# A change to a kernel

A Trainium2 kernel in raw Bass. Each change is traced through the code before it is run; then its result is given, and at the end why.

## The inputs

The reference program's inputs, by name, type and shape:

~~~text
x: float32 [3327, 256]
adj: float32 [3327, 3327]
L0_gnn_W: float32 [256, 256]
L0_gnn_b: float32 [256]
L0_ffn_gate_w: float32 [256, 8]
L0_ffn_gate_b: float32 [8]
L0_ffn_w1: float32 [8, 256, 1024]
L0_ffn_b1: float32 [8, 1024]
L0_ffn_w2: float32 [8, 1024, 256]
L0_ffn_b2: float32 [8, 256]
L1_gnn_W: float32 [256, 256]
L1_gnn_b: float32 [256]
L1_ffn_ln1_g: float32 [256]
L1_ffn_ln1_b: float32 [256]
L1_ffn_ln2_g: float32 [256]
L1_ffn_ln2_b: float32 [256]
L1_ffn_wq: float32 [256, 256]
L1_ffn_bq: float32 [256]
L1_ffn_wk: float32 [256, 256]
L1_ffn_bk: float32 [256]
L1_ffn_wv: float32 [256, 256]
L1_ffn_bv: float32 [256]
L1_ffn_wo: float32 [256, 256]
L1_ffn_bo: float32 [256]
L1_ffn_router_w: float32 [256, 8]
L1_ffn_router_b: float32 [8]
L1_ffn_w1: float32 [8, 256, 1024]
L1_ffn_b1: float32 [8, 1024]
L1_ffn_w2: float32 [8, 1024, 256]
L1_ffn_b2: float32 [8, 256]
~~~

## The kernel

This version passes the check below. Parts that the changes do not touch are left out, as marked.

~~~python
import numpy as np
from contextlib import ExitStack
import concourse.bass as bass
from concourse import mybir
F32 = mybir.dt.float32
F32R = mybir.dt.float32r
BF16 = mybir.dt.bfloat16
I32 = mybir.dt.int32
ALU = mybir.AluOpType
ACT = mybir.ActivationFunctionType
AX = mybir.AxisListType
ds = bass.ds
TOKENS, D, HID, EXPERTS, HEADS = 3327, 256, 1024, 8, 8
P = 128
DK = D // HEADS
NT = -(-TOKENS // P)
NP = NT * P
KT = D // P
HT = HID // P
LAST = TOKENS - (NT - 1) * P
CHUNK = 256
NCH = NP // CHUNK
# ... lines 23 to 25 left out
HG = HEADS // 4
# ... lines 27 to 47 left out
def constants(nc, m, t, s):
# ... lines 49 to 53 left out
    with nc.sbuf_tensor(named("adj_rows"), [P, ROW_RING, NP], F32) as adj_rows, \
# ... lines 55 to 58 left out
        def _(pool):
# ... lines 60 to 70 left out
            c.inc(pool.affine_select(out=m.real[:], in_=m.ones[:, 0:NT], compare_op=ALU.is_gt, fill=0.0,
                                     base=TOKENS, pattern=[[-P, NT]], channel_multiplier=-1))
# ... lines 73 to 121 left out
        def sb(name, shape):
            return self.stack.enter_context(self.nc.sbuf_tensor(named("bn_" + name), shape, F32))
# ... lines 124 to 160 left out
def inverse_roots(nc, m, s):
    guard, rooted = s("guarded"), s("rooted")
    with nc.sbuf_tensor(named("deg_tmp"), [P, 4, NT], F32) as tmp, nc.Block() as block:
# ... lines 164 to 217 left out
def transposed_products(nc, m, s, src, products, take_act, take_dve, n_psum, affine=None, tail_sp=None, on_pool=None):
    turned, copied, multiplied = s("turned"), s("copied"), s("multiplied")
    act_took, dve_took = s("act_took"), s("dve_took")
    with nc.sbuf_tensor(named("xt"), [P, 2, KT, P], F32) as xt, nc.psum_tensor(named("ps_turn"), [P, 2, 512], F32) as ps_turn, \
            nc.psum_tensor(named("ps_prod"), [P, 2, n_psum, 512], F32) as ps, nc.Block() as block:
        @block.tensor
        def _(pe):
            def turn(k):
                if k >= 2:
                    pe.wait_ge(copied, k - 1)
                for j in range(KT):
                    last = pe.transpose(ps_turn[:, k % 2, j * P:(j + 1) * P], src[:, k, j * P:(j + 1) * P], m.ident[:])
# ... lines 230 to 242 left out
        def _(act):
            def copy(k):
# ... lines 245 to 247 left out
                for j in range(KT):
                    if affine:
                        last = act.activation(xt[:, k % 2, j, :], ps_turn[:, k % 2, j * P:(j + 1) * P], ACT.Identity,
                                              bias=affine[1][:, j:j + 1], scale=affine[0][:, j:j + 1])
                if not affine:
                    last = act.activation(xt[:, k % 2].rearrange("p j n -> p (j n)"), ps_turn[:, k % 2, 0:D], ACT.Copy)
# ... lines 254 to 275 left out
RCHUNK = 512
PIECE = 2
PIECES = NT // PIECE
PIECE_RING = 4
RAW_RING = 6
def graph_layer(nc, m, t, s, w, dis, bias, relu, slots, chunks):
    widths = [min(RCHUNK, NP - c * RCHUNK) for c in range(-(-NP // RCHUNK))]
    jobs = [(c, pc) for c in range(len(widths)) for pc in range(PIECES)]
# ... lines 284 to 288 left out
    hi_made, lo_made, used = s("hi_made"), s("lo_made"), s("pieces_used")
    evacuated, multiplied, taken, chain = s("sums_evacuated"), s("rows_multiplied"), s("rows_taken"), s("rows_added")
    zero_made, cleared = s("zero_made"), s("slots_cleared")
    m.pool_dma.append(cleared)
    with ExitStack() as ctx:
        def sb(name, shape, dt=F32):
            return ctx.enter_context(nc.sbuf_tensor(named(name), shape, dt))
# ... lines 296 to 300 left out
        sums, tmp = sb("gnn_sums", [P, 2, KT, RCHUNK]), sb("gnn_tmp", [P, 2, D])
        zeros = sb("zeros", [P, ZERO_COLS])
        acc = ctx.enter_context(nc.psum_tensor(named("ps_acc"), [P, 2, KT, RCHUNK], F32))
        ps = ctx.enter_context(nc.psum_tensor(named("ps_gnn"), [P, RCHUNK // P, 512], F32))
        block = ctx.enter_context(nc.Block())
        @block.gpsimd
        def _(pool):
            pool.memset(zeros[:], 0.0).then_inc(zero_made, 1)
            pool.wait_ge(zero_made, 1)
            cols = chunks * CHUNK // P * D
# ... lines 311 to 346 left out
        def _(pe):
            def rows_times_w(c):
                pe.wait_ge(evacuated, c + 1)
                for i in range(widths[c] // P):
                    if c:
                        pe.wait_ge(taken, first_row_tile[c - 1] + i + 1)
                    for j in range(KT):
                        last = pe.matmul(ps[:, i, 0:D], sums[:, c % 2, j, i * P:(i + 1) * P], w[:, j, :],
                                         start=j == 0, stop=j == KT - 1)
                    last.then_inc(multiplied, 1)
            for g, (c, pc) in enumerate(jobs):
# ... lines 358 to 364 left out
                for a in range(PIECE):
                    k = PIECE * pc + a
                    at = slice(a * n, (a + 1) * n)
                    for j in range(KT):
                        cols = slice(j * P, (j + 1) * P)
# ... lines 370 to 372 left out
                        last = pe.matmul(out, y_lo[:, k, cols], hi[:, g % PIECE_RING, at], start=False, stop=k == NT - 1)
# ... lines 374 to 378 left out
        def _(dve):
# ... lines 380 to 388 left out
            def take(c):
                for i in range(widths[c] // P):
                    k = first_row_tile[c] + i
                    dve.wait_ge(multiplied, k + 1)
                    if k >= 2:
                        dve.wait_ge(chain, k - 1)
                    dve.scalar_tensor_tensor(tmp[:, k % 2, :], ps[:, i, 0:D], dis[:, k:k + 1], bias,
                                             ALU.mult, ALU.add).then_inc(taken, 1)
                    dve.wait_ge(taken, k + 1)
                    if relu:
                        dve.scalar_tensor_tensor(m.x[:, k, :], tmp[:, k % 2, :], 0.0, m.x[:, k, :], ALU.max, ALU.add).then_inc(chain, 1)
                    else:
                        dve.tensor_tensor(m.x[:, k, :], tmp[:, k % 2, :], m.x[:, k, :], ALU.add).then_inc(chain, 1)
# ... lines 402 to 419 left out
def mixture_routes(nc, m, s, bias, top, capacity, chunks, slot_sets, weights, idle_pool=None):
    c_act, c_dve, c_pe = s("route_exp"), s("route_dve"), s("route_sums")
    with ExitStack() as ctx:
        def sb(name, shape, dt=F32):
            return ctx.enter_context(nc.sbuf_tensor(named("rt_" + name), shape, dt))
# ... lines 425 to 428 left out
        steps, full = sb("steps", [P, EXPERTS, NCH]), sb("full", [P, EXPERTS])
        ends, base = sb("ends", [P, EXPERTS + 1]), sb("base", [P, EXPERTS])
# ... lines 431 to 433 left out
        ps = ctx.enter_context(nc.psum_tensor(named("ps_rank"), [P, 2, 512], F32))
# ... lines 435 to 521 left out
        def _(pe):
            for r in range(rounds):
                pe.wait_ge(c_dve, mask_at[r])
                flat = mask[:].rearrange("p t e -> p (t e)")
# ... lines 526 to 537 left out
def expert_layers(nc, m, t, s, layer, chunks, slots, results):
# ... lines 539 to 546 left out
    TT = CHUNK // P
    W = KT * HID
    PAIRS = HT // 2
    with ExitStack() as ctx:
        def sb(name, shape, dt=F32):
            return ctx.enter_context(nc.sbuf_tensor(named("ex_" + name), shape, dt))
        w, w_hi, w_lo = sb("w", [P, 2, 2, W]), sb("w_hi", [P, 2, 2, W], F32R), sb("w_lo", [P, 2, 2, W], F32R)
        b1, b2 = sb("b1", [P, 2, HT]), sb("b2", [P, 2, D])
        rows = sb("rows", [P, 2, TT, D])
# ... lines 556 to 558 left out
        ps_t = ctx.enter_context(nc.psum_tensor(named("ps_ex_t"), [P, KT, 512], F32))
        ps_h = ctx.enter_context(nc.psum_tensor(named("ps_ex_h"), [P, 4, 512], F32))
        ps_o = ctx.enter_context(nc.psum_tensor(named("ps_ex_o"), [P, TT, 512], F32))
# ... lines 562 to 581 left out
        def arrived(eng, n, k):
            eng.wait_ge(loaded[k], n * 24 + (48 - 24 * k))
        @block.tensor
        def _(pe):
            def turn(n, k):
                arrived(pe, n, k)
                for a in range(TT):
                    for j in range(KT):
                        last = pe.transpose(ps_t[:, j, a * P:(a + 1) * P], rows[:, k, a, j * P:(j + 1) * P], m.ident[:])
                last.then_inc(turned, 1)
# ... lines 592 to 596 left out
            def one(n, k, has_next):
                pe.wait_ge(rows_lo, n + 1)
                pe.wait_ge(weights_lo, n * 2 + 5)
                for h in range(HT):
                    pe.wait_ge(gelu_made, n * HT + (h + 1))
                    for j in range(KT):
                        at = slice(j * HID + h * P, j * HID + (h + 1) * P)
                        last = three(ps_h[:, h % 4, 0:CHUNK], w_hi[:, k, 0, at], w_lo[:, k, 0, at],
                                     rt_hi[:, j, :], rt_lo[:, j, :], j == 0, j == KT - 1)
                    last.then_inc(hidden_ps, 1)
                if has_next:
                    turn(n + 1, 1 - k)
                pe.wait_ge(out_made, n + 2)
                pe.wait_ge(hidden_lo, n * PAIRS + 2 * PAIRS)
                pe.wait_ge(weights_lo, n * 2 + 6)
                for a in range(TT):
                    for h in range(HT):
                        at, rows_at = slice(h * D, (h + 1) * D), slice(a * P, (a + 1) * P)
                        last = three(ps_o[:, a, 0:D], hid_hi[:, h, rows_at], hid_lo[:, h, rows_at],
                                     w_hi[:, k, 1, at], w_lo[:, k, 1, at], h == 0, h == HT - 1)
                last.then_inc(out_ps, 1)
            each_chunk(pe, one)
        @block.scalar
        def _(act):
            act.sem_inc(gelu_made, 4)
            def prepare(n, k):
                act.wait_ge(turned, n + 1)
                act.activation(rt_hi[:], ps_t[:, :, 0:CHUNK], ACT.Copy).then_inc(rows_hi, 1)
                arrived(act, n, k)
                for layer in range(2):
                    act.activation(w_hi[:, k, layer, :], w[:, k, layer, :], ACT.Copy).then_inc(weights_hi, 1)
            prepare(0, 0)
            def one(n, k, has_next):
                act.wait_ge(bias_loaded[k], n * 16 + (32 - 16 * k))
                for h in range(HT):
                    act.wait_ge(hidden_ps, n * HT + (h + 1))
                    if h % 2 == 0:
                        act.wait_ge(hidden_lo, n * PAIRS + (h // 2 + 1))
                    act.activation(hid[:, h, :], ps_h[:, h % 4, 0:CHUNK], ACT.Gelu, bias=b1[:, k, h:h + 1]).then_inc(gelu_made, 1)
                if has_next:
                    prepare(n + 1, 1 - k)
            each_chunk(act, one)
        @block.vector
        def _(dve):
            dve.sem_inc(out_ps, 1)
            dve.sem_inc(out_made, 2)
            dve.sem_inc(hidden_lo, PAIRS)
            dve.sem_inc(weights_lo, 4)
            def prepare(n, k):
                dve.wait_ge(rows_hi, n + 1)
                dve.tensor_tensor(rt_lo[:], ps_t[:, :, 0:CHUNK], rt_hi[:].bitcast(F32), ALU.subtract).then_inc(rows_lo, 1)
# ... lines 648 to 652 left out
            def one(n, k, has_next):
                dve.wait_ge(out_ps, n + 1)
                for q in range(PAIRS):
                    two = slice(2 * q, 2 * q + 2)
                    dve.wait_ge(gelu_made, n * HT + (2 * q + 6))
                    dve.tensor_copy(hid_hi[:, two, :], hid[:, two, :]).then_inc(hidden_hi, 1)
                    dve.wait_ge(hidden_hi, n * PAIRS + (q + 1))
                    dve.tensor_tensor(hid_lo[:, two, :], hid[:, two, :], hid_hi[:, two, :].bitcast(F32), ALU.subtract).then_inc(hidden_lo, 1)
                if has_next:
                    prepare(n + 1, 1 - k)
                dve.wait_ge(bias_loaded[k], n * 16 + (32 - 16 * k))
                dve.wait_ge(out_ps, n + 2)
                dve.wait_ge(res_free, n + 1)
                dve.tensor_tensor(res[:, k], ps_o[:, :, 0:D], b2[:, k, :].rearrange("p (a d) -> p a d", a=1).broadcast_to([P, TT, D]),
                                  ALU.add).then_inc(out_made, 1)
            each_chunk(dve, one)
            dve.wait_ge(out_made, chunks + 2)
        @block.gpsimd
        def _(pool):
            pool.sem_inc(res_free, 2)
            with pool.Fori(0, chunks // 2) as i:
                for k in range(2):
                    n = i * 2 + k
                    pool.wait_ge(out_made, n + 3)
                    pool.dma_start(results[ds(i * 2 * CHUNK + k * CHUNK, CHUNK), :].rearrange("(a p) d -> p a d", p=P),
                                   res[:, k]).then_inc(stored[k], 16)
                    pool.wait_ge(stored[k], i * 16 + 16)
                    pool.sem_inc(res_free, 1)
def mixture_gather(nc, m, s, results, gets, weights, x):
    RING = 4
    come = [s(f"row_come{k}") for k in range(RING)]
    added = s("row_added")
    with nc.sbuf_tensor(named("got"), [P, RING, D], F32) as got, nc.Block() as block:
        jobs = [(k, c) for k in range(NT) for c in range(len(gets))]
        @block.gpsimd
        def _(pool):
            for n, (k, c) in enumerate(jobs):
                if n >= RING:
                    pool.wait_ge(added, n - RING + 1)
                pool.indirect_dma_start(out=got[:, n % RING, :], out_offset=None, in_=results,
                                        in_offset=bass.IndirectOffsetOnAxis(gets[c][:, k:k + 1], 0)).then_inc(come[n % RING], 16)
        @block.vector
        def _(dve):
            for n, (k, c) in enumerate(jobs):
                dve.wait_ge(come[n % RING], 16 * (n // RING) + 16)
                if n:
                    dve.wait_ge(added, n)
                dve.scalar_tensor_tensor(x[:, k, :], got[:, n % RING, :], weights[c][:, k:k + 1], x[:, k, :],
                                         ALU.mult, ALU.add).then_inc(added, 1)
            dve.wait_ge(added, len(jobs))
def gate_logits(nc, m, s, src, w):
    def products(pe, xt, ps):
        for j in range(KT):
            last = pe.matmul(ps[:, 0, 0:EXPERTS], xt[:, j, :], w[:, j, :], start=j == 0, stop=j == KT - 1)
        return last
    def take_act(act, k, ps, took):
        act.activation(m.logits[:, k, :], ps[:, 0, 0:EXPERTS], ACT.Copy).then_inc(took, 1)
    def take_dve(dve, k, ps, act_took, took):
        dve.sem_inc(took, 1)
# ... lines 712 to 715 left out
        def sb(name, shape, dt=F32):
            return ctx.enter_context(nc.sbuf_tensor(f"mx{layer}_" + name, shape, dt))
# ... lines 718 to 722 left out
        expert_layers(nc, m, t, s, layer, chunks, slots, results)
        mixture_gather(nc, m, s, results, [get for _, get in slot_sets], weights, x)
def project(nc, m, t, s):
    loaded, kept, bias_added = s("qkv_loaded"), [s("qk_kept0"), s("qk_kept1")], s("bias_added")
    G = 2 * HG
    with nc.sbuf_tensor(named("wqk"), [P, 2, KT, D], F32) as wqk, nc.sbuf_tensor(named("wv"), [P, KT, D], F32) as wv, \
            nc.sbuf_tensor(named("qk_hi"), [P, 2, G, P], F32R) as hi, nc.sbuf_tensor(named("qk_lo"), [P, 2, G, P], F32R) as lo:
        with nc.Block() as block:
            @block.sync
            def _(sp):
                sp.dma_start(wqk[:, 0], t["wq"]).then_inc(loaded, 16)
                sp.dma_start(wqk[:, 1], t["wk"]).then_inc(loaded, 16)
                sp.dma_start(wv[:], t["wv"]).then_inc(loaded, 16)
                sp.wait_ge(loaded, 48)
        def products(pe, xt, ps):
            for g in range(G):
                for j in range(KT):
                    pe.matmul(ps[:, 0, g * P:(g + 1) * P], wqk[:, g // HG, j, g % HG * P:(g % HG + 1) * P], xt[:, j, :],
                              start=j == 0, stop=j == KT - 1)
            for j in range(KT):
                last = pe.matmul(ps[:, 1, 0:D], xt[:, j, :], wv[:, j, :], start=j == 0, stop=j == KT - 1)
            return last
        def take_act(act, k, ps, took):
            if k >= 2:
                act.wait_ge(kept[k % 2], k // 2 * 32)
            for g in range(G):
                last = act.activation(hi[:, k % 2, g, :], ps[:, 0, g * P:(g + 1) * P], ACT.Identity,
                                      bias=m.cols[:, 4 + g:5 + g])
            last.then_inc(took, 1)
        def take_dve(dve, k, ps, act_took, took):
            dve.tensor_tensor(m.xhat[:, k, :], ps[:, 1, 0:D], m.rows[:, 4, :], ALU.add)
            dve.wait_ge(act_took, k + 1)
            for g in range(G):
                last = dve.scalar_tensor_tensor(lo[:, k % 2, g, :], ps[:, 0, g * P:(g + 1) * P], m.cols[:, 4 + g:5 + g],
                                                hi[:, k % 2, g, :].bitcast(F32), ALU.add, ALU.subtract)
            last.then_inc(took, 1)
        def store(sp, act_took, dve_took):
            for k in range(NT):
                sp.wait_ge(act_took, k + 1)
                sp.wait_ge(dve_took, k + 1)
                for n, part in enumerate((hi, lo)):
                    sp.dma_start(m.qk[n, :, :, k * P:(k + 1) * P].rearrange("g p n -> p g n"),
                                 part[:, k % 2].bitcast(F32)).then_inc(kept[k % 2], 16)
            for k in range(2):
                sp.wait_ge(kept[k], 16 * NT)
        def add_output_bias(pool):
            pool.tensor_tensor(m.x[:], m.x[:], m.rows[:, 5:6, :].broadcast_to([P, NT, D]), ALU.add).then_inc(bias_added, 1)
            pool.wait_ge(bias_added, 1)
        transposed_products(nc, m, s, m.xhat, products, take_act, take_dve, 2,
                            affine=(m.cols[:, 0:2], m.cols[:, 2:4]), tail_sp=store, on_pool=add_output_bias)
# ... lines 773 to 1036 stand in the diff
    project(nc, m, t, s)
    attend(nc, m, t, s)
def second_mixture(nc, m, t, s):
    normalise(nc, m, s, m.x, m.xhat)
    scaled, loaded, added = s("ln2_scaled"), s("x_back"), s("back_added")
    with nc.sbuf_tensor(named("x_back"), [P, NT, D], F32) as back, nc.Block() as block:
        @block.sync
        def _(sp):
            sp.dma_start(back[:].rearrange("p t d -> p (t d)"), m.x_kept).then_inc(loaded, 16)
        @block.gpsimd
        def _(pool):
            pool.wait_ge(loaded, 16)
            pool.tensor_tensor(m.x[:], m.x[:], back[:], ALU.add).then_inc(added, 1)
            pool.wait_ge(added, 1)
        @block.vector
        def _(dve):
            dve.tensor_tensor(m.xhat[:], m.xhat[:], m.rows[:, 2:3, :].broadcast_to([P, NT, D]), ALU.mult).then_inc(scaled, 1)
            dve.wait_ge(scaled, 1)
            dve.tensor_tensor(m.xhat[:], m.xhat[:], m.rows[:, 3:4, :].broadcast_to([P, NT, D]), ALU.add).then_inc(scaled, 1)
            dve.wait_ge(scaled, 2)
    mixture(nc, m, t, s, 1, m.xhat, m.router, m.bias8[:, 1, :], CAPACITY, MOE1_CHUNKS, m.slots1, m.results1, m.x)
class Memory:
    def __init__(self, nc, ctx):
        def sb(name, shape, dt=F32):
            return ctx.enter_context(nc.sbuf_tensor("k_" + name, shape, dt))
        def dram(name, shape):
            return nc.dram_tensor(name, shape, F32).ap()
        self.pool_dma = []
        self.x, self.xhat = sb("x", [P, NT, D]), sb("xhat", [P, NT, D])
        self.ident, self.ident_b = sb("ident", [P, P]), sb("ident_b", [P, P], BF16)
        self.ones, self.before = sb("ones", [P, P]), sb("before", [P, P])
        self.real, self.token, self.token_f = sb("real", [P, NT]), sb("token", [P, NT], I32), sb("token_f", [P, NT])
        self.iota, self.falling = sb("iota", [P, 64]), sb("falling", [P, EXPERTS])
        self.multiples = sb("multiples", [P, NCH])
        self.deg, self.dis0, self.dis1 = sb("deg", [P, NT]), sb("dis0", [P, NT]), sb("dis1", [P, NT])
        self.mean, self.rs = sb("mean", [P, NT]), sb("rs", [P, NT])
        self.wg0, self.wg1 = sb("wg0", [P, KT, D]), sb("wg1", [P, KT, D])
        self.gate, self.router = sb("gate", [P, KT, EXPERTS]), sb("router", [P, KT, EXPERTS])
        self.rows, self.cols = sb("rows", [P, N_ROWS, D]), sb("cols", [P, N_COLS])
        self.bias8, self.logits = sb("bias8", [P, 2, EXPERTS]), sb("logits", [P, NT, EXPERTS])
        self.owner = sb("owner", [P, 64], I32)
        self.slots0 = dram("slots0", [MOE0_CHUNKS * CHUNK + TOP_K * NP, D])
        self.slots1 = dram("slots1", [MOE1_CHUNKS * CHUNK + NP, D])
        self.results0, self.results1 = dram("results0", [MOE0_CHUNKS * CHUNK, D]), dram("results1", [MOE1_CHUNKS * CHUNK, D])
        self.x_kept, self.qk = dram("x_kept", [P, NT * D]), dram("qk_parts", [2, 2 * HG, P, NP])
def program(nc, t, out, phases="gnn0 moe0 gnn1 att moe1"):
    NAMES.clear()
    with ExitStack() as ctx:
        used = [0]
        def stage():
            taken = []
            def sem(name):
                used[0] += 1
                taken.append(nc.alloc_semaphore(f"{name}_{used[0]}"))
# ... lines 1091 to 1093 left out
        first, s = stage()
        constants(nc, m, t, s)
        inverse_roots(nc, m, s)
        if "gnn0" in phases:
            graph_layer(nc, m, t, s, m.wg0, m.dis0, m.rows[:, 0, :], False, m.slots0, MOE0_CHUNKS)
        if "moe0" in phases:
            _, s = stage()
            normalise(nc, m, s, m.x, m.xhat)
            mixture(nc, m, t, s, 0, m.xhat, m.gate, m.bias8[:, 0, :], None, MOE0_CHUNKS, m.slots0, m.results0, m.x,
                    idle_pool=lambda: nc.clear_and_free_semaphores([x for x in first if x is not m.pool_dma[0]]))
        if "gnn1" in phases:
            _, s = stage()
            row_stats(nc, m, s)
            graph_layer(nc, m, t, s, m.wg1, m.dis1, m.rows[:, 1, :], True, m.slots1, MOE1_CHUNKS)
# ... lines 1108 to 1113 left out
        _, s = stage()
        put = s("out_stored")
        with nc.Block() as block:
            @block.sync
            def _(sp):
                sp.dma_start(out, m.x[:]).then_inc(put, 16)
                sp.wait_ge(put, 16)
def host_layout(inputs):
    g = {k: np.asarray(v) for k, v in inputs.items()}
    x = np.zeros((NP, D), np.float32)
    x[:TOKENS] = g["x"]
    adj = np.zeros((NP, NP), np.float32)
    adj[:TOKENS, :TOKENS] = g["adj"]
    by_row = adj.T.reshape(PIECES, PIECE, P, NP)
    whole = NP // RCHUNK * RCHUNK
    head = by_row[..., :whole].reshape(PIECES, PIECE, P, whole // RCHUNK, RCHUNK).transpose(3, 0, 2, 1, 4)
    tail = by_row[..., whole:].transpose(0, 2, 1, 3)
    a = {"x": x.reshape(NT, P, D).transpose(1, 0, 2), "adj": adj,
         "adjT": head.reshape(-1, P, PIECE * RCHUNK), "adjT_tail": tail.reshape(PIECES, P, -1)}
# ... lines 1133 to 1138 left out
    rows = ("L0_gnn_b", "L1_gnn_b", "L1_ffn_ln2_g", "L1_ffn_ln2_b", "L1_ffn_bv", "L1_ffn_bo")
    a["rows"] = np.broadcast_to(np.stack([g[n] for n in rows]), (P, N_ROWS, D))
    a["cols"] = np.concatenate([g[n].reshape(KT, P).T for n in ("L1_ffn_ln1_g", "L1_ffn_ln1_b", "L1_ffn_bq", "L1_ffn_bk")], 1)
# ... lines 1142 to 1159 left out
~~~

## The check

Each version is built for the chip and then run in the instruction-level simulator with its race detector on. The run must end, and the outputs must be finite and agree with the reference within bounds. A version can fail by a data race, a semaphore race, a deadlock, NaN or inf, wrong values, a read of memory that it has not written, or a refusal by the build. The simulator fills memory that was never written with NaN and refuses most reads of bytes that still belong to an earlier tile. The race detector takes semaphore waits and drains, with what follows from them, as order. Queue order serves between TensorE's matmuls and transposes, except in the row-tile case below; on another engine it does not order a compute instruction's write after an earlier compute instruction's read, whatever the distance. It also counts as data races, when nothing orders them, two engines on one PSUM bank and 32-partition quadrant, reads included; two matmuls from different row tiles of one tiling mode into one bank and quadrant; and two Pool instructions in which different Q7 cores both read or both write the same 16 partitions, the cores being counted from each operand's start partition. A wait on an engine's compute instruction covers its earlier compute instructions. Most reads of SBUF or PSUM bytes last written under another tensor's name are refused, padding included.

## Change 1, to the kernel above

~~~diff
--- before.py
+++ after.py
@@ -773,264 +773,261 @@
 KEYS = 512
 STACK = 3 * DK
 FOUR = 4
-RING = 4
-POOL_TILES = [k for k in range(NT - 4) if k % 4 != 2]
-def up_to(tiles, k):
-    return sum(x <= k for x in tiles) if k >= 0 else -sum(x > NT + k for x in tiles)
+QT = CHUNK // P
+RING = 6
+POOL_TILES = [i * 23 // 13 for i in range(14)]
+POOL_ADDS = len(POOL_TILES) - 1
+CYCLES = NT // 2
+BLOCKS = HG * NCH
+MAX_AHEAD, ROW_AT, DIVIDE_AT, OUT_AT = 19, 9, 1, 4
+K_PIECES = [(0, 7), (7, 14), (14, 20), (20, NT)]
+def attention_jobs():
+    jobs = {}
+    count = 0
+    full = [("max", qt, hp, kc) for kc in range(NP // KEYS) for qt in range(QT) for hp in range(2)]
+    full += [("tail", 0, hp, NP // KEYS) for hp in range(2)]
+    for cycle in range(-MAX_AHEAD, BLOCKS * CYCLES + OUT_AT + 1):
+        now = []
+        ahead, j = divmod(cycle + MAX_AHEAD, CYCLES)
+        if ahead < BLOCKS:
+            now += [(kind, ahead) + rest for kind, *rest in (tuple(f) for f in full[2 * j:2 * j + 2]) for rest in [tuple(rest)]]
+        g, c = divmod(cycle, CYCLES)
+        if c == ROW_AT and g + 1 < BLOCKS:
+            now.append(("row", g + 1, 0, 0, 0))
+        if c == OUT_AT and g >= 1:
+            now.append(("out", g - 1, 0, 0, 0))
+        jobs[cycle] = [(count + n,) + job for n, job in enumerate(now)]
+        count += len(now)
+    return jobs
 def attend(nc, m, t, s):
-    KC = -(-NP // KEYS)
-    QT = CHUNK // P
-    N_MAX = QT * FOUR * KC
-    SPREAD = 3
-    MAX_TILES, ROW_TILE = NT - 3, NT - 2
-    DIVIDE_AT, WO_AT = 8, 16
-    ahead = [("max", c) for c in range(N_MAX)] + [("row", half) for half in range(2)]
-    finish = [("out", a) for a in range(QT)]
-    X_BANKS, S_BANKS = 3, 3
-    NH = 2 * NT
-    skipped = [("skip", a) for a in range(QT)]
-    def uses(hg, b, has_next):
-        last = skipped if isinstance(b, int) and b <= 0 else finish
-        order = ahead[:WO_AT] + last + ahead[WO_AT:] if has_next else finish + finish + skipped
-        base = (b + 1) * N_USES + hg * PER_HG
-        return [(kind, c, base + n, n % X_BANKS) for n, (kind, c) in enumerate(order)]
-    N_USES = len(ahead) + len(finish)
-    PER_HG = N_USES * NCH + 3 * QT
-    assert N_USES % X_BANKS == 0 and 3 * QT % X_BANKS == 0
+    jobs = attention_jobs()
+    flat = [job for cycle in sorted(jobs) for job in jobs[cycle]]
+    last_max = {job[2]: job[0] for job in flat if job[1] == "tail"}
+    freed_by_act = [sum(job[1] == "row" for job in flat[:n + 1]) for n in range(len(flat))]
+    UNITS = 2 * NT
+    S_BANKS = 3
     scale = float(DK) ** -0.5
-    k_loaded = [s(f"k_loaded{h}") for h in range(FOUR)]
+    k_loaded = [s(f"k_loaded{p}") for p in range(len(K_PIECES))]
+    keys_loaded, queries_loaded = [s("keys_loaded0"), s("keys_loaded1")], [s("queries_loaded0"), s("queries_loaded1")]
     q_loaded, wo_loaded = [s("q_loaded0"), s("q_loaded1")], s("wo_loaded")
     ones_row = s("ones_row")
     scored, exped, used = s("scored"), s("exped"), s("probs_used")
-    x_made, x_free, max_made, rows_made, context = s("x_made"), s("x_free"), s("max_made"), s("rows_made"), s("context")
-    pool_added, summed = s("pool_added"), s("summed")
+    x_made, x_free, max_made, rows_made = s("x_made"), s("x_free"), s("max_made"), s("rows_made")
+    pool_added, summed, evacuated, context = s("pool_added"), s("summed"), s("evacuated"), s("context")
     with ExitStack() as ctx:
         def sb(name, shape, dt=F32):
             return ctx.enter_context(nc.sbuf_tensor(named("at_" + name), shape, dt))
         def pb(name, shape):
             return ctx.enter_context(nc.psum_tensor("ps_" + name, shape, F32))
         kst, qst = sb("kst", [STACK + 1, FOUR, NP], F32R), sb("qst", [STACK + 1, 2, FOUR, CHUNK], F32R)
+        keys, queries = sb("keys", [P, HG, NP], F32R), sb("queries", [P, 2, CHUNK], F32R)
         probs, wo = sb("probs", [P, RING, FOUR, CHUNK]), sb("wo", [P, HG, D])
         pool_sum = sb("pool_sum", [P, 2, FOUR, CHUNK])
-        part_max, maxima = sb("part_max", [P, QT * FOUR, KC]), sb("maxima", [P, QT * FOUR], BF16)
-        rden, cx = sb("rden", [P, CHUNK]), sb("cx", [P, CHUNK])
-        ps_s, ps_oz = pb("s", [P, S_BANKS, 2, CHUNK]), pb("oz", [P, 2, 2, CHUNK])
-        ps_x = pb("x", [P, X_BANKS, 512])
+        part_max, maxima = sb("part_max", [P, FOUR, QT, NP // KEYS + 1]), sb("maxima", [P, FOUR * QT], BF16)
+        oz, rden, cx = sb("oz", [P, 2, CHUNK]), sb("rden", [P, CHUNK]), sb("cx", [P, CHUNK])
+        ps_s, ps_oz = pb("s", [P, S_BANKS, 2, CHUNK]), pb("oz", [P, 2, CHUNK])
+        ps_x = pb("x", [P, 4, KEYS])
         block = ctx.enter_context(nc.Block())
-        def blocks(eng, one):
-            for hg in range(HG):
-                one(hg, -1, 1, True)
-                one(hg, 0, 0, True)
-                with eng.Fori(0, (NCH - 3) // 2) as i:
-                    one(hg, i * 2 + 1, 1, True)
-                    one(hg, i * 2 + 2, 0, True)
-                one(hg, NCH - 2, 1, True)
-                one(hg, NCH - 1, 0, False)
-        def bank(par, j):
-            return (j + par) % S_BANKS
-        def slot(par, k):
-            return (par * NT + k) % RING
         @block.sync
         def _(sp):
+            def load_stack(hg, piece):
+                cols = slice(K_PIECES[piece][0] * P, K_PIECES[piece][1] * P)
+                for r, part in enumerate((0, 0, 1)):
+                    sp.dma_start(kst[r * DK:(r + 1) * DK, :, cols].bitcast(F32),
+                                 m.qk[part, HG + hg, :, cols].rearrange("(h p) n -> p h n", p=DK)).then_inc(k_loaded[piece], 16)
+            def load_keys(hg):
+                sp.dma_start(keys[:, hg, :].bitcast(F32), m.qk[0, HG + hg]).then_inc(keys_loaded[hg], 16)
+            def load_queries(g):
+                hg, b = divmod(g, NCH)
+                if g >= 2:
+                    sp.wait_ge(x_made, last_max[g - 2] + 1)
+                sp.dma_start(queries[:, g % 2, :].bitcast(F32), m.qk[0, hg, :, b * CHUNK:(b + 1) * CHUNK]).then_inc(queries_loaded[g % 2], 16)
+            def load_query_stack(g):
+                hg, b = divmod(g, NCH)
+                if g >= 2:
+                    sp.wait_ge(scored, (g - 1) * UNITS)
+                for r, part in enumerate((0, 1, 0)):
+                    sp.dma_start(qst[r * DK:(r + 1) * DK, g % 2, :, :].bitcast(F32),
+                                 m.qk[part, hg, :, b * CHUNK:(b + 1) * CHUNK].rearrange("(h p) n -> p h n", p=DK)).then_inc(q_loaded[g % 2], 16)
+            load_queries(0)
+            load_keys(0)
+            load_queries(1)
+            load_query_stack(0)
+            for piece in range(len(K_PIECES)):
+                load_stack(0, piece)
+            load_query_stack(1)
             sp.dma_start(wo[:], t["wo"]).then_inc(wo_loaded, 16)
-            def load_queries(hg, b, par):
-                sp.wait_ge(scored, hg * NCH * NH + 2 * NH if isinstance(b, int) else b * NH + (hg * NCH + 1) * NH)
-                for r, part in enumerate((0, 1, 0)):
-                    sp.dma_start(qst[r * DK:(r + 1) * DK, par, :, :].bitcast(F32),
-                                 m.qk[part, hg, :, ds(b * CHUNK, CHUNK)].rearrange("(h p) n -> p h n", p=DK)).then_inc(q_loaded[par], 16)
-            for hg in range(HG):
-                load_queries(hg, 0, 0)
-                for h in range(FOUR):
-                    for r, part in enumerate((0, 0, 1)):
-                        sp.dma_start(kst[r * DK:(r + 1) * DK, h, :].bitcast(F32),
-                                     m.qk[part, HG + hg, h * DK:(h + 1) * DK, :]).then_inc(k_loaded[h], 16)
-                with sp.Fori(0, NCH // 2) as i:
-                    load_queries(hg, i * 2 + 1, 1)
-                    load_queries(hg, i * 2 + 2, 0)
+            load_keys(1)
+            load_queries(2)
+            for g in range(2, BLOCKS):
+                if g + 1 < BLOCKS and g != NCH + 1:
+                    load_queries(g + 1)
+                load_query_stack(g)
+                if g == NCH:
+                    for piece, (_, end) in enumerate(K_PIECES):
+                        if piece == 2:
+                            load_queries(g + 2)
+                        sp.wait_ge(scored, (NCH - 1) * UNITS + 2 * end)
+                        load_stack(1, piece)
         @block.gpsimd
         def _(pool):
             pool.memset(kst[STACK:STACK + 1].bitcast(F32), 1.0).then_inc(ones_row, 1)
-            pool.sem_inc(pool_added, RING)
-            def one(hg, b, par, has_next):
-                if isinstance(b, int) and b < 0:
-                    return
-                g = b + hg * NCH
+            for g in range(BLOCKS):
                 for n, k in enumerate(POOL_TILES[1:], 1):
-                    pool.wait_ge(exped, g * NH + (2 * k + 2 + S_BANKS))
+                    tile = g * NT + k
+                    pool.wait_ge(exped, 2 * tile + 2)
                     if n == 1:
-                        pool.wait_ge(summed, g + 1)
-                        pool.tensor_tensor(pool_sum[:, par], probs[:, slot(par, POOL_TILES[0])], probs[:, slot(par, k)], ALU.add)\
-                            .then_inc(pool_added, 2)
+                        if g >= 2:
+                            pool.wait_ge(summed, g - 1)
+                        pool.tensor_tensor(pool_sum[:, g % 2], probs[:, (g * NT + POOL_TILES[0]) % RING], probs[:, tile % RING],
+                                           ALU.add).then_inc(pool_added, 1)
                     else:
-                        pool.wait_ge(pool_added, g * len(POOL_TILES) + (n + RING))
-                        pool.tensor_tensor(pool_sum[:, par], pool_sum[:, par], probs[:, slot(par, k)], ALU.add).then_inc(pool_added, 1)
-            blocks(pool, one)
+                        pool.wait_ge(pool_added, g * POOL_ADDS + n - 1)
+                        pool.tensor_tensor(pool_sum[:, g % 2], pool_sum[:, g % 2], probs[:, tile % RING], ALU.add).then_inc(pool_added, 1)
         @block.tensor
         def _(pe):
-            pe.sem_inc(scored, 2 * NH)
-            pe.sem_inc(used, RING)
-            pe.sem_inc(summed, 2)
-            def use_x(hg, b, par, kind, c, u, turn):
-                if kind == "skip":
-                    pe.wait_ge(x_free, u + X_BANKS)
-                    pe.sem_inc(x_made, 1)
-                elif kind == "max":
-                    h, qt, kc = c // (QT * KC), c // KC % QT, c % KC
-                    n = min(KEYS, NP - kc * KEYS)
-                    if isinstance(b, int) and b < 0 and qt == 0 and kc == 0:
-                        pe.wait_ge(k_loaded[h], (hg + 1) * 48)
-                    pe.wait_ge(x_free, u + 1)
-                    pe.matmul(ps_x[:, turn, 0:n], qst[0:STACK, 1 - par, h, qt * P:(qt + 1) * P],
-                              kst[0:STACK, h, kc * KEYS:kc * KEYS + n], start=True, stop=True).then_inc(x_made, 1)
+            def scores(g, k):
+                hg = g // NCH
+                for n, (start, _) in enumerate(K_PIECES):
+                    if k == start and g % NCH == 0:
+                        pe.wait_ge(k_loaded[n], 48 * (hg + 1))
+                for j in range(2):
+                    unit = (g * NT + k) * 2 + j
+                    if unit >= S_BANKS:
+                        pe.wait_ge(exped, unit - S_BANKS + 1)
+                    for hh in range(2):
+                        last = pe.matmul(ps_s[:, unit % S_BANKS, hh, :], kst[:, 2 * j + hh, k * P:(k + 1) * P],
+                                         qst[:, g % 2, 2 * j + hh, :], start=True, stop=True)
+                    last.then_inc(scored, 1)
+            def shares(source, rows, stop):
+                for h in range(FOUR):
+                    last = pe.matmul(ps_oz[h * DK:(h + 1) * DK, 1, :], m.ones[0:rows, 0:DK], source[0:rows, h, :],
+                                     start=False, stop=stop, skip_group_check=True)
+                return last
+            def values(g, k):
+                hg, tile = g // NCH, g * NT + k
+                rows = LAST if k == NT - 1 else P
+                pe.wait_ge(exped, 2 * tile + 2)
+                if k == 0 and g:
+                    pe.wait_ge(evacuated, g)
+                for h in range(FOUR):
+                    last = pe.matmul(ps_oz[h * DK:(h + 1) * DK, 0, :], m.xhat[0:rows, k, (hg * FOUR + h) * DK:(hg * FOUR + h + 1) * DK],
+                                     probs[0:rows, tile % RING, h, :], start=k == 0, stop=k == NT - 1, skip_group_check=True)
+                if k not in POOL_TILES:
+                    last = shares(probs[:, tile % RING], rows, False)
+                last.then_inc(used, 1)
+            def close(g):
+                pe.wait_ge(pool_added, (g + 1) * POOL_ADDS)
+                shares(pool_sum[:, g % 2], P, True).then_inc(summed, 1)
+            def run(job):
+                u, kind, g, qt, hp, kc = job
+                pair = u % 2 * 2
+                if u >= 2 and flat[u - 2][1] == "row":
+                    pe.wait_ge(rows_made, freed_by_act[u - 2])
+                elif u >= 2:
+                    pe.wait_ge(x_free, u - 1 - freed_by_act[u - 2])
+                if kind == "max":
+                    if qt == hp == kc == 0:
+                        pe.wait_ge(queries_loaded[g % 2], g // 2 * 16 + 16)
+                        pe.wait_ge(keys_loaded[g // NCH], 16)
+                    for hh in range(2):
+                        at = slice((2 * hp + hh) * DK, (2 * hp + hh + 1) * DK)
+                        last = pe.matmul(ps_x[:, pair + hh, :], queries[at, g % 2, qt * P:(qt + 1) * P],
+                                         keys[at, g // NCH, kc * KEYS:(kc + 1) * KEYS], start=True, stop=True)
+                elif kind == "tail":
+                    for q in range(QT):
+                        for hh in range(2):
+                            at = slice((2 * hp + hh) * DK, (2 * hp + hh + 1) * DK)
+                            last = pe.matmul(ps_x[:, pair + hh, q * CHUNK:q * CHUNK + NP - kc * KEYS], queries[at, g % 2, q * P:(q + 1) * P],
+                                             keys[at, g // NCH, kc * KEYS:NP], start=True, stop=True)
                 elif kind == "row":
+                    pe.wait_ge(max_made, g + 1)
+                    for h in range(FOUR):
+                        for q in range(QT):
+                            last = pe.matmul(ps_x[STACK:STACK + 1, pair + h // 2, h % 2 * CHUNK + q * P:h % 2 * CHUNK + (q + 1) * P],
+                                             maxima[:, h * QT + q:h * QT + q + 1], m.ident_b[:], start=True, stop=True)
+                else:
+                    pe.wait_ge(context, 2 * (g + 1))
+                    for q in range(QT):
+                        last = pe.matmul(ps_x[:, pair + q, 0:D], cx[:, q * P:(q + 1) * P], wo[:, g // NCH, :], start=True, stop=True)
+                last.then_inc(x_made, 1)
+            pe.wait_ge(ones_row, 1)
+            pe.wait_ge(wo_loaded, 16)
+            for cycle in sorted(jobs):
+                g, c = divmod(cycle, CYCLES)
+                if 0 <= g < BLOCKS:
                     if c == 0:
-                        pe.wait_ge(max_made, b + (hg * NCH + 2))
-                    pe.wait_ge(x_free, u + 1)
-                    for hh in range(2):
-                        for qt in range(QT):
-                            col = (c * 2 + hh) * QT + qt
-                            last = pe.matmul(ps_x[STACK:STACK + 1, turn, hh * CHUNK + qt * P:hh * CHUNK + (qt + 1) * P],
-                                             maxima[:, col:col + 1], m.ident_b[:], start=True, stop=True)
-                    last.then_inc(x_made, 1)
-                else:
-                    if c == 0:
-                        pe.wait_ge(context, (b + hg * NCH) * 2)
-                    pe.wait_ge(x_free, u + 1)
-                    pe.matmul(ps_x[:, turn, 0:D], cx[:, c * P:(c + 1) * P], wo[:, hg, :], start=True, stop=True).then_inc(x_made, 1)
-            def scores(hg, b, par, k, between):
-                g = b + hg * NCH
-                if k == 0:
-                    pe.wait_ge(rows_made, g + 1)
-                for j in (2 * k, 2 * k + 1):
-                    sooner = 0 if par or k else (2 if j == 0 and isinstance(b, int) else 1)
-                    pe.wait_ge(exped, g * NH + (j + 1 + sooner))
-                    for hh in range(2):
-                        h = j % 2 * 2 + hh
-                        last = pe.matmul(ps_s[:, bank(par, j), hh, :], kst[:, h, k * P:(k + 1) * P], qst[:, par, h, :],
-                                         start=True, stop=True)
-                    last.then_inc(scored, 1)
-                    if j % 2 == 0:
-                        between()
-            def sums(par, source, rows, stop):
-                for h in range(FOUR):
-                    last = pe.matmul(ps_oz[h * DK:(h + 1) * DK, par, 1, :], m.ones[0:rows, 0:DK],
-                                     source[0:rows, h, :], start=False, stop=stop, skip_group_check=True)
-                return last
-            direct = [k for k in range(NT) if k not in POOL_TILES]
-            def values(hg, b, par, k):
-                g = b + hg * NCH
-                pe.wait_ge(exped, g * NH + (2 * k + 2 + S_BANKS))
-                rows = LAST if k == NT - 1 else P
-                for h in range(FOUR):
-                    lanes = slice(h * DK, (h + 1) * DK)
-                    last = pe.matmul(ps_oz[lanes, par, 0, :], m.xhat[0:rows, k, (hg * FOUR + h) * DK:(hg * FOUR + h + 1) * DK],
-                                     probs[0:rows, slot(par, k), h, :], start=k == 0, stop=k == NT - 1,
-                                     skip_group_check=True)
-                if k in direct:
-                    last = sums(par, probs[:, slot(par, k)], rows, False)
-                last.then_inc(used, 1)
-            def one(hg, b, par, has_next):
-                first = isinstance(b, int) and b < 0
-                todo = uses(hg, b, has_next)
-                if first and hg == 0:
-                    pe.wait_ge(ones_row, 1)
-                    pe.wait_ge(wo_loaded, 16)
-                if has_next:
-                    if first:
-                        pe.wait_ge(q_loaded[0], 48 * (hg * (NCH // 2 + 1) + 1))
-                    elif par == 0:
-                        pe.wait_ge(q_loaded[1], b * 24 + 48 * (hg * (NCH // 2) + 1))
-                    else:
-                        pe.wait_ge(q_loaded[0], b * 24 + (24 + 48 * (hg * (NCH // 2 + 1) + 1)))
-                if first:
-                    for use in todo:
-                        use_x(hg, b, par, *use)
-                    return
-                g = b + hg * NCH
-                todo, after = (todo, []) if has_next else (todo[:QT], todo[QT:])
-                tail = ahead[N_MAX:] if has_next else []
-                done = [0]
-                def use_up_to(n):
-                    while done[0] < n:
-                        use_x(hg, b, par, *todo[done[0]])
-                        done[0] += 1
-                for k in range(NT):
-                    goal = [min(len(todo) - len(tail), (len(todo) - len(tail)) * (SPREAD * k + j + 1) // (SPREAD * MAX_TILES))
-                            for j in range(SPREAD)]
-                    if k >= ROW_TILE:
-                        goal = [len(todo)] * SPREAD
-                    scores(hg, b, par, k, lambda: use_up_to(goal[0]))
-                    use_up_to(goal[1])
-                    if k:
-                        values(hg, b, par, k - 1)
-                    use_up_to(goal[2])
-                values(hg, b, par, NT - 1)
-                pe.wait_ge(pool_added, g * len(POOL_TILES) + (len(POOL_TILES) + RING))
-                sums(par, pool_sum[:, par], P, True).then_inc(summed, 1)
-                for use in after:
-                    use_x(hg, b + 1, par, *use)
-            blocks(pe, one)
+                        pe.wait_ge(q_loaded[g % 2], g // 2 * 48 + 48)
+                        pe.wait_ge(rows_made, g + 1)
+                    scores(g, 2 * c)
+                    scores(g, 2 * c + 1)
+                for job in jobs[cycle]:
+                    run(job)
+                if g >= 0 and c:
+                    if g < BLOCKS:
+                        values(g, 2 * c - 2)
+                        values(g, 2 * c - 1)
+                elif g >= 1:
+                    values(g - 1, NT - 2)
+                    values(g - 1, NT - 1)
+                    close(g - 1)
         @block.scalar
         def _(act):
-            act.sem_inc(exped, S_BANKS)
-            def one(hg, b, par, has_next):
-                if isinstance(b, int) and b < 0:
-                    if hg:
-                        act.wait_ge(used, hg * NCH * NT + RING)
-                        act.wait_ge(pool_added, hg * NCH * len(POOL_TILES) + RING)
-                    return
-                g = b + hg * NCH
-                for j in range(NH):
-                    k = j // 2
-                    act.wait_ge(scored, g * NH + (j + 1 + 2 * NH))
-                    if j % 2 == 0:
-                        act.wait_ge(used, g * NT + (k + 1))
-                        act.wait_ge(pool_added, g * len(POOL_TILES) + (up_to(POOL_TILES, k - RING) + RING))
-                    act.activation(probs[:, slot(par, k), j % 2 * 2:j % 2 * 2 + 2], ps_s[:, bank(par, j)], ACT.Exp, scale=scale).then_inc(exped, 1)
-            blocks(act, one)
+            def exponentials(g, k):
+                tile = g * NT + k
+                if tile >= RING:
+                    act.wait_ge(used, tile - RING + 1)
+                    before, kb = divmod(tile - RING, NT)
+                    if kb in POOL_TILES:
+                        act.wait_ge(pool_added, before * POOL_ADDS + max(1, POOL_TILES.index(kb)))
+                for j in range(2):
+                    act.wait_ge(scored, 2 * tile + j + 1)
+                    act.activation(probs[:, tile % RING, 2 * j:2 * j + 2], ps_s[:, (2 * tile + j) % S_BANKS], ACT.Exp,
+                                   scale=scale).then_inc(exped, 1)
+            for cycle in sorted(jobs):
+                g, c = divmod(cycle, CYCLES)
+                if 0 <= g < BLOCKS:
+                    exponentials(g, 2 * c)
+                    exponentials(g, 2 * c + 1)
+                for u, kind, block_of, *_ in jobs[cycle]:
+                    if kind == "row":
+                        act.wait_ge(x_made, u + 1)
+                        act.activation(qst[STACK:STACK + 1, block_of % 2, :, :].rearrange("p h n -> p (h n)"),
+                                       ps_x[STACK:STACK + 1, u % 2 * 2:u % 2 * 2 + 2, :].rearrange("p a n -> p (a n)"),
+                                       ACT.Copy, scale=-1.0).then_inc(rows_made, 1)
+                if g >= 1 and c == 0:
+                    act.wait_ge(summed, g)
+                    if g >= 2:
+                        act.wait_ge(context, 2 * (g - 1))
+                    act.activation(oz[:], ps_oz[:], ACT.Copy).then_inc(evacuated, 1)
         @block.vector
         def _(dve):
-            dve.sem_inc(x_free, X_BANKS)
-            def divide(hg, b, par):
-                g = b + hg * NCH
-                dve.wait_ge(summed, g + 3)
-                dve.reciprocal(rden[:], ps_oz[:, par, 1, :]).then_inc(context, 1)
-                dve.wait_ge(context, g * 2 + 1)
-                dve.tensor_tensor(cx[:], ps_oz[:, par, 0, :], rden[:], ALU.mult).then_inc(context, 1)
-            def read_x(hg, b, par, kind, c, u, turn):
+            def take(job):
+                u, kind, g, qt, hp, kc = job
+                pair, heads = slice(u % 2 * 2, u % 2 * 2 + 2), slice(2 * hp, 2 * hp + 2)
                 dve.wait_ge(x_made, u + 1)
-                if kind == "skip":
-                    dve.sem_inc(x_free, 1)
-                elif kind == "max":
-                    kc = c % KC
-                    dve.tensor_reduce(part_max[:, c // KC, kc:kc + 1], ps_x[:, turn, 0:min(KEYS, TOKENS - kc * KEYS)],
-                                      AX.X, ALU.max).then_inc(x_free, 1)
-                    if c == N_MAX - 1:
-                        dve.wait_ge(x_free, u + 1 + X_BANKS)
-                        dve.tensor_reduce(maxima[:], part_max[:], AX.X, ALU.max).then_inc(max_made, 1)
-                elif kind == "row":
-                    dve.tensor_scalar(qst[STACK:STACK + 1, 1 - par, c * 2:c * 2 + 2, :].rearrange("p h n -> p (h n)"),
-                                      ps_x[STACK:STACK + 1, turn, :], -1.0, None, ALU.mult).then_inc(x_free, 1)
-                    if c == 1:
-                        dve.wait_ge(x_free, u + 1 + X_BANKS)
-                        dve.sem_inc(rows_made, 1)
+                if kind == "max":
+                    dve.tensor_reduce(part_max[:, heads, qt, kc], ps_x[:, pair, :], AX.X, ALU.max).then_inc(x_free, 1)
+                elif kind == "tail":
+                    both = ps_x[:, pair, :].rearrange("p a (q n) -> p a q n", q=QT)
+                    dve.tensor_reduce(part_max[:, heads, :, kc], both[:, :, :, 0:TOKENS - kc * KEYS], AX.X, ALU.max).then_inc(x_free, 1)
+                    if hp == 1:
+                        dve.wait_ge(x_free, u + 1 - freed_by_act[u])
+                        dve.tensor_reduce(maxima[:], part_max[:].rearrange("p h q k -> p (h q) k"), AX.X, ALU.max).then_inc(max_made, 1)
                 else:
-                    xs = m.x[:, ds(b * QT + (c - QT), 1), :].rearrange("p a d -> p (a d)")
-                    dve.tensor_tensor(xs, ps_x[:, turn, 0:D], xs, ALU.add).then_inc(x_free, 1)
-            def one(hg, b, par, has_next):
-                first = isinstance(b, int) and b < 0
-                todo = uses(hg, b, has_next)
-                todo, after = (todo, []) if has_next else (todo[:QT], todo[QT:])
-                for n, use in enumerate(todo):
-                    if n == (DIVIDE_AT if has_next else 0) and not first and not (isinstance(b, int) and b == 0):
-                        divide(hg, b - 1, 1 - par)
-                    read_x(hg, b, par, *use)
-                if not has_next:
-                    divide(hg, b, par)
-                    for use in after:
-                        read_x(hg, b + 1, par, *use)
-            blocks(dve, one)
-            dve.wait_ge(x_free, HG * PER_HG + X_BANKS)
+                    b = g % NCH * QT
+                    dve.tensor_tensor(m.x[:, b:b + QT, :], ps_x[:, pair, 0:D], m.x[:, b:b + QT, :], ALU.add).then_inc(x_free, 1)
+            for cycle in sorted(jobs):
+                g, c = divmod(cycle, CYCLES)
+                for job in jobs[cycle]:
+                    if job[1] != "row":
+                        take(job)
+                if g >= 1 and c == DIVIDE_AT:
+                    dve.wait_ge(evacuated, g)
+                    dve.reciprocal(rden[:], oz[:, 1, :]).then_inc(context, 1)
+                    dve.wait_ge(context, 2 * g - 1)
+                    dve.tensor_tensor(cx[:], oz[:, 0, :], rden[:], ALU.mult).then_inc(context, 1)
+            dve.wait_ge(x_free, len(flat) - freed_by_act[-1])
 def attention(nc, m, t, s):
     normalise(nc, m, s, m.x, m.x, keep=m.x_kept)
     normalise(nc, m, s, m.x, m.xhat)
~~~

### Trace

1. The hunk, in order:
   - Constants: `RING = 6`, `POOL_TILES`, `K_PIECES`, and a new static schedule `attention_jobs()`.
   - `attend` header: job indices `last_max` and `freed_by_act`, semaphores `keys_loaded`, `queries_loaded`, `evacuated`.
   - Buffers: new `keys`, `queries`, `oz`; `part_max` reshaped; `maxima` [P, 8] BF16; PSUM `ps_s` 3 banks, `ps_oz` 1, `ps_x` 4.
   - Sync: loads unrolled, with the key stack in pieces.
   - Pool: adds unrolled.
   - TensorE: `scores`, `values`, `close`, and `run(job)` for the x jobs.
   - ScalarE: exponentials, row copies into `qst[96]`, evacuation of `ps_oz`.
   - VectorE: reductions, division and residual add.

2. Constants. NT = 26, NP = 3328, NCH = 13, HG = 2, BLOCKS = 26, CYCLES = 13, UNITS = 52, LAST = 127. `full` has 6·2·2 + 2 = 26 entries, two for each of 13 cycles. With MAX_AHEAD = 19, block g's maxima run in cycles 13g−19 to 13g−7. Block 0 occupies −19 to −7.

3. Space. The printed persistent tensors come to 53248 (x, xhat) + 768 + 1024 + 312 + 288 + 52 + 312 + 208 + 4096 + 128 + 6144 + about 32 + 64 + 832 + 256 = 67764 bytes. Attention adds 53248 + 8192 + 26624 + 2048 + 24576 + 2048 + 8192 + 224 + 16 + 2048 + 1024 + 1024 = 129264. The sum of 197028 leaves about 15 KiB of the about 208 KiB usable. PSUM is 3 + 1 + 4 = 8 banks, which is exactly full.

4. Does the schedule produce only real jobs at negative cycles? The conditions are `g, c = divmod(cycle, CYCLES)` and `if c == ROW_AT and g + 1 < BLOCKS`.
   - Cycle −19: (−2, 7), two max jobs, u = 0 and 1.
   - Cycle −18: (−2, 8), u = 2 and 3.
   - Cycle −17: (−2, 9), u = 4 and 5, and c equals ROW_AT. The test is −1 < 26, which is true, so `("row", -1, 0, 0, 0)` is appended as u = 6.
   - Cycle −4: (−1, 9), the real row job of block 0.
   
   The out condition has `g >= 1`; the row condition has no lower bound. There are therefore 27 row jobs, and the first belongs to block −1.

5. What does TensorE do with u = 6? The reuse wait is on u − 2 = 4, a max job: `x_free` must reach 6 − 1 − 0 = 5. VectorE meets it after reductions 0 to 4. Then `pe.wait_ge(max_made, g + 1)` is a wait for 0, which always passes. The eight matmuls follow at once: `pe.matmul(ps_x[STACK:STACK + 1, ...], maxima[:, h * QT + q:...], m.ident_b[:], ...)`. They read all eight columns of `maxima` on 128 partitions.

6. Who has written `maxima` by then? The only writer is `dve.tensor_reduce(maxima[:], ...).then_inc(max_made, 1)`, under `tail` with hp == 1. For block 0 the tail jobs are full[24:26], at j = 12, cycle −7. No earlier instruction writes the tensor, and VectorE's own order cannot bring that reduction ahead of u = 6. TensorE itself issues the tail matmul that `dve.wait_ge(x_made, u + 1)` needs only after u = 6. The read comes before any write on every schedule. The bytes are either never written (NaN) or last written under an earlier stage's tensor name; this SBUF region lies about 193 KB up, where the expert stage's large tensors were probably placed.

7. Does the read also race? The later write of `maxima` follows `x_made` from a later TensorE instruction, which covers u = 6. It is not a data race.

8. Does the extra row break later counts? ScalarE writes `qst[96, -1 % 2 = 1]` and raises `rows_made` to 1. `freed_by_act` counts it, so the x-bank waits agree. `pe.wait_ge(rows_made, g + 1)` is now one too low: at cycle 325 block 25 waits for 26, while its own row is the 27th. `scores(25, 0)` also waits for `exped` at unit − 2, which is met by an exponential of block 24's last tiles. That comes after the row copy (cycle 321) on ScalarE, and a wait on it covers the earlier copy. The slack closes there. Parity 1 of row 96 is rewritten by block 1's row before its use, so the garbage would not reach the result if the read were allowed.

9. Row tiles in the max jobs: hh = 0 and 1 start at different partitions but write banks `pair` and `pair + 1`. Job u + 1 uses the other pair, and job u + 2 waits for the evacuation. Two row tiles never share a bank in flight.

10. `ps_oz` shares one bank between values and shares. The k = 0 value matmul has start=True, which by the Trainium skill's PSUM page clears the bits of the bank for its quadrant. The first direct tile is k = 2, since POOL_TILES is 0, 1, 3, 5, 7, 8, 10, 12, 14, 15, 17, 19, 21, 23. Its shares find clear bits and overwrite, then later ones add. No second start falls within the block. `evacuated >= g` stands before the next k = 0.

11. Could slot waits deadlock? At block g, cycle 0, ScalarE needs `used` for tiles 20 and 21 of block g − 1. TensorE issued values up to 23 in the previous cycle. Tile 21 has index 12, and pool adds up to 12 depend only on exponentials up to tile 21 and on older `summed`. No cycle shows.

12. Output: b = g % 13 · 2 is at most 24, so `m.x[:, 24:26]` stays inside. VectorE divides at c = 1, and TensorE waits for `context` at c = 4, so that order holds.

13. Weighing. The remaining slot, bank and count checks close. The one fault is the row job for block −1, whose zero wait lets TensorE read `maxima` before its first write. It comes at the very start of attention and is certain. The forecast is a refused read of unwritten or foreign bytes.

Verdict before the run: it reads memory that it has not written, or goes out of bounds (chance of passing: 4 in 100).

### Result

The version read memory that it had not written, or went out of bounds.

~~~text
RuntimeError: Attempt to read data for sbuf tensor at_maxima_104 (id: 129) accessed memory that's potentially conflicting with
  - zeros_76 (line 295, 
~~~

## Trying a fix

Steps 4 to 6 hold: block −1's row job reads `at_maxima_104` (id 129) over bytes last owned by `graph_layer`'s `zeros_76` (line 295; the rest is cut). Its guard belongs in the schedule. Separately, `part_max` lacks a wait between the `maxima` reduction and the next block's overwrite.

~~~diff
--- before.py
+++ after.py
@@ -793,5 +793,5 @@
             now += [(kind, ahead) + rest for kind, *rest in (tuple(f) for f in full[2 * j:2 * j + 2]) for rest in [tuple(rest)]]
         g, c = divmod(cycle, CYCLES)
-        if c == ROW_AT and g + 1 < BLOCKS:
+        if c == ROW_AT and 0 <= g + 1 < BLOCKS:
             now.append(("row", g + 1, 0, 0, 0))
         if c == OUT_AT and g >= 1:
@@ -1015,4 +1015,5 @@
                         dve.wait_ge(x_free, u + 1 - freed_by_act[u])
                         dve.tensor_reduce(maxima[:], part_max[:].rearrange("p h q k -> p (h q) k"), AX.X, ALU.max).then_inc(max_made, 1)
+                        dve.wait_ge(max_made, g + 1)
                 else:
                     b = g % NCH * QT
~~~

Exactly 26 row jobs remain, each after its block's maxima, so `rows_made` again matches `g + 1` and every bank count is derived from the same list. The added VectorE wait is on its own preceding instruction, hence cannot deadlock, and orders the read of `part_max` before its reuse. No space is added. The remaining risk is an unseen build limit or another race behind the first fault. Chance of passing: 84 in 100.

The patched version passed the check.

The pass confirms that the lower bound removes the refused read. It cures that fault and gives up nothing, for the removed job served no block. The wait on `max_made` orders a pair that VectorE's queue order does not; it holds VectorE until each `maxima` reduction is complete. The two hunks ran together, so the need for the wait is not proven, and the patched version was not run on a chip.

## Why change 1 failed

The check's rule that most reads of SBUF or PSUM bytes last written under another tensor's name are refused decides the case. Before the change, block −1's row use waited for `b + (hg * NCH + 2)`, which is at least 1, so `maxima` had been written.

For `part_max` the rule is that, outside TensorE, queue order does not order a compute instruction's write after an earlier compute instruction's read. Before the change, VectorE's wait on `x_free` after the second row copy covered the `maxima` reduction. The change moved the row copies to ScalarE, dropped that wait and starts block g + 1's max jobs (cycle 13g−6) before block g's row job (cycle 13g−4).

By the code, a chip would not be harmed by the refused read. The garbage reaches only `qst[96]` of parity 1, which block 1's row rewrites before `scores(1, 0)`. The surplus `rows_made` count is covered by the `rows_made` wait two jobs after each row job, and for block 25 by the `exped` wait (not run).

The trace in hindsight. The forecast was right, and steps 4 to 6 decided it. Step 6 guessed the owner as "the expert stage's large tensors"; the message names a tensor of the graph layer.

Step 13 goes too far in "The one fault is the row job for block −1". No step examined `part_max`. The next block's first reduction overwrites it after the `maxima` reduction reads it, with no VectorE wait that covers that reduction between them. By the check's rule that is a data race behind the first failure (not run alone). The patched version closes it with `dve.wait_ge(max_made, g + 1)`.

To carry over. When a static schedule starts at negative cycles, evaluate each job's condition at the first cycles, and look for a block index below 0 whose waits shrink to 0. For every scratch buffer that one instruction of an engine other than TensorE reads and a later one of the same engine overwrites, check also that a wait or an explicit drain between the two covers the read.
